# A change to a kernel

A Trainium2 kernel in raw Bass. Each change is traced through the code before it is run; then its result is given, and at the end why.

## The inputs

The reference program's inputs, by name, type and shape:

~~~text
x: float32 [6250, 256]
src: int32 [200000]
dst: int32 [200000]
L0_gnn_W1: float32 [256, 512]
L0_gnn_a_src1: float32 [4, 128]
L0_gnn_a_dst1: float32 [4, 128]
L0_gnn_b1: float32 [512]
L0_gnn_prelu_w: float32 []
L0_gnn_W2: float32 [512, 256]
L0_gnn_a_src2: float32 [1, 256]
L0_gnn_a_dst2: float32 [1, 256]
L0_gnn_b2: float32 [256]
L0_mix_wq: float32 [256, 256]
L0_mix_wk: float32 [256, 256]
L0_mix_wv: float32 [256, 256]
L0_mix_wo: float32 [256, 256]
L0_mix_bo: float32 [256]
L0_mix_ln_k_g: float32 [64]
L0_mix_ln_k_b: float32 [64]
L0_mix_ln_v_g: float32 [64]
L0_mix_ln_v_b: float32 [64]
L0_ffn_Wg: float32 [256, 8]
L0_ffn_bg: float32 [8]
L0_ffn_W1: float32 [8, 256, 1024]
L0_ffn_b1: float32 [8, 1024]
L0_ffn_W2: float32 [8, 1024, 256]
L0_ffn_b2: float32 [8, 256]
~~~

## The kernel

This version passes the check below. Parts that the changes do not touch are left out, as marked.

~~~python
from contextlib import ExitStack
import concourse.bass as bass
from concourse import mybir
ALU = mybir.AluOpType
ACT = mybir.ActivationFunctionType
F32 = mybir.dt.float32
I32 = mybir.dt.int32
BF16 = mybir.dt.bfloat16
AX_X = mybir.AxisListType.X
P = 128
N = 6250
D = 256
DK = D // P
NT = -(-N // P)
NP = NT * P
LAST = N - (NT - 1) * P
U = 7
TRIPS = NT // U
UPARTS = ((0, 4), (4, U))
assert TRIPS * U == NT
EDGES = 200000
TPS = 2
# ... lines 23 to 26 left out
HEADS1 = 4
F1 = 512
MIX_HEADS = 8
HD = 64
EPS = 1e-5
SLOPE = 0.2
# ... lines 33 to 37 left out
SP = SJ * P
CS = 10
# ... lines 40 to 42 left out
GROUP = 4
CGROUPS = CT // GROUP
BLOCK_ROW = 2 * TPS * P + 2
HALF_ROW = 264
ROW1 = 2 * HALF_ROW
ROW2 = HALF_ROW
# ... lines 49 to 53 left out
NEXP = 8
# ... lines 55 to 57 left out
class Memory:
    program = None
    def __init__(self, nc, ctx, stage):
        self.nc, self.ctx, self.stage = nc, ctx, stage
        self.sems = []
        self.starts = []
        Memory.program = Memory.program or ctx
    def sb(self, name, shape, dt=F32):
        return self.ctx.enter_context(self.nc.sbuf_tensor(f"{self.stage}_{name}", shape, dt))
    def ps(self, name, shape, dt=F32):
        return self.ctx.enter_context(self.nc.psum_tensor(f"{self.stage}_{name}", shape, dt))
    def swdge_sem(self, name):
        self.sems.append(self.program.enter_context(self.nc.semaphore(f"{self.stage}_{name}")))
        return self.sems[-1]
    def sem(self, name, starts=0):
        self.sems.append(self.ctx.enter_context(self.nc.semaphore(f"{self.stage}_{name}")))
        self.starts.append((self.sems[-1], starts))
        return self.sems[-1]
    def clear_semaphores(self):
        with self.nc.Block() as block:
            @block.sync
            def _(sp):
                for sem in self.sems:
                    sp.sem_clear(sem)
                for sem, starts in self.starts:
                    if starts:
                        sp.sem_inc(sem, starts)
def after(engine, sem, n):
    engine.wait_ge(sem, n + 1)
def part_of(j):
    return 0 if j < UPARTS[0][1] else 1
def spread(ap, axis, n):
    shape = list(ap.shape)
    return ap.unsqueeze(axis).to_broadcast(shape[:axis] + [n] + shape[axis:])
def by_head(ap, heads, f):
    parts = ap.shape[-1] // HALF_ROW
    of = ap.rearrange("p (a c) -> p a c", a=parts)[:, :, 0:heads * (f + 1)]
    return of.rearrange("p a (h f) -> p a h f", h=heads)
def constants(nc, k):
    with nc.sbuf_tensor("node_i", [P, NT], I32) as node_i, nc.sbuf_tensor("count_i", [P, P], I32) as count_i, nc.Block() as block:
        @block.gpsimd
        def _(pool):
            nc.gpsimd.memset(k["ident"][:, :], 0.0)
            nc.gpsimd.memset(k["ones"][:, :], 1.0)
            nc.gpsimd.memset(k["zeros"][:, :], 0.0)
            nc.gpsimd.iota(node_i[:, :], [[P, NT]], base=0, channel_multiplier=1)
            nc.gpsimd.iota(count_i[:, :], [[1, P]], base=0, channel_multiplier=0)
            pool.drain()
            nc.gpsimd.affine_select(out=k["ident"][:, :], in_=k["ident"][:, :], compare_op=ALU.not_equal, fill=1.0,
                                    base=0, pattern=[[-1, P]], channel_multiplier=1)
            nc.gpsimd.tensor_copy(k["node"][:, :], node_i[:, :])
            nc.gpsimd.tensor_copy(k["count"][:, :], count_i[:, :])
def first_pass(nc, k, d):
    with ExitStack() as ctx:
# ... lines 112 to 114 left out
        avec = m.sb("avec", [P, 2 * HEADS1, P])
        aprod = m.sb("aprod", [P, HEADS1, P])
# ... lines 117 to 125 left out
        h_out = m.sb("h_out", [P, U, ROW1])
# ... lines 127 to 156 left out
        through = m.sb("through", [P, 2, SJ, TPS])
# ... lines 158 to 160 left out
        pH = m.ps("pH", [P, 2, F1])
# ... lines 162 to 168 left out
        XPARTS = [(c, min(c + XP, NT)) for c in range(0, NT, XP)]
# ... lines 170 to 172 left out
        weights_in = m.sem("weights_in")
        weights_ready = m.sem("weights_ready")
        stats_done = m.sem("stats_done")
        root_done = m.sem("root_done")
        normed = m.sem("normed")
        turned = m.sem("turned")
        turned_out = m.sem("turned_out")
        multiplied = m.sem("multiplied")
        h_copied = m.sem("h_copied")
        a_copied = m.sem("a_copied")
        row_ready = m.sem("row_ready")
        tails_cleared = m.sem("tails_cleared")
# ... lines 185 to 205 left out
        with nc.Block() as block:
# ... lines 207 to 236 left out
                        sp.dma_start(d["h1"].rearrange("(t p) c -> p t c", p=P)[:, tiles, :], h_out[:, lo:hi, :]).then_inc(stored[s], 16)
# ... lines 238 to 243 left out
            def _(pool):
                nc.gpsimd.iota(window_i[:, :], [[1, NW]], base=1, channel_multiplier=0)
                pool.drain()
                nc.gpsimd.tensor_copy(window[:, :], window_i[:, :])
                pool.drain()
                pool.sem_inc(window_ready, 1)
                pool.wait_ge(run_row_ready, 1)
                pool.indirect_dma_start(run_i[:, :], None, d["dst"].rearrange("(r c) -> r c", c=C),
                                        bass.IndirectOffsetOnAxis(ap=row_i[:, 0:1], axis=0)).then_inc(run_in, 16)
                pool.wait_ge(walk_ready, 1)
                for j in range(SJ):
                    pool.indirect_dma_start(edges[:, j, :], None, d["edges"],
                                            bass.IndirectOffsetOnAxis(ap=etile_i[:, j:j + 1], axis=0)).then_inc(edges_in, 16)
# ... lines 257 to 286 left out
            def _(dve):
# ... lines 288 to 308 left out
                def attention_weights():
                    dve.wait_ge(weights_in, 16 * WLOADS)
                    for kk in range(DK):
                        for s in range(2):
                            nc.vector.tensor_tensor(aprod[:, :, :], w1[:, kk, :].rearrange("p (h f) -> p h f", f=P),
                                                    avec[:, s * HEADS1:(s + 1) * HEADS1, :], ALU.mult)
                            dve.drain()
                            nc.vector.tensor_reduce(wa[:, kk, s * HEADS1:(s + 1) * HEADS1], aprod[:, :, :], AX_X, ALU.add)
                            dve.drain()
                    dve.sem_inc(weights_ready, 1)
# ... lines 319 to 331 left out
                def norm(t):
# ... lines 333 to 354 left out
                    nc.vector.tensor_scalar(diag[:, :], k["ident"][:, 0:NW], rowend[:, 0:1], None, ALU.mult).then_inc(ends_ready, 1)
# ... lines 356 to 404 left out
                def copy_table(q):
# ... lines 406 to 408 left out
                    to = (meta[:, 0, steps, :], meta[:, 1, steps, :], index[:, steps, :])[n]
# ... lines 410 to 434 left out
                    nc.vector.tensor_copy(k["attn1"][:, t, :], pA[:, t % 2, 0:2 * HEADS1]).then_inc(a_copied, 1)
# ... lines 436 to 440 left out
            def _(pe):
                def turn(t):
                    pe.wait_ge(normed, t + 1)
                    for kk in range(DK):
                        last = nc.tensor.transpose(pT[:, t % 2, kk * P:(kk + 1) * P], xn[:, t % U, kk * P:(kk + 1) * P],
                                                   k["ident"][:, :])
                    last.then_inc(turned, 1)
# ... lines 448 to 453 left out
                        nc.tensor.transpose(turned_w, at_window[:, :], k["ident"][:, :]).then_inc(windows_turned, 1)
# ... lines 455 to 487 left out
def walk_pass(nc, k, d, layer, H, A, F, attn, acc, table):
    HP = H // A
    FH = F // H
    OUT = HP * (FH + 2)
    WIDE = OUT + HP
    RS = 2 if H > 1 else 3
# ... lines 494 to 496 left out
    HA = H - 1 if H > 1 else H
    RK = H * (CT + 1)
    SPREAD = 3 * 2 * H
    AHEAD = RS * CS
# ... lines 501 to 504 left out
    with ExitStack() as ctx:
# ... lines 506 to 512 left out
        goal = m.sb("goal", [P, CS, 3, 2 * H], BF16)
        resets = m.sb("resets", [RK, 2, 2, P])
        through = m.sb("through", [1, 2, 2, H, CT + 1])
# ... lines 516 to 532 left out
        if mixing:
# ... lines 534 to 558 left out
            pS = m.ps("pS", [P, 2, P])
# ... lines 560 to 585 left out
        peak = pC[:, 196:196 + RK]
# ... lines 587 to 594 left out
        rows_in = [m.swdge_sem(f"rows_in{r}") for r in range(RS)]
# ... lines 596 to 610 left out
        weights_ready = m.sem("weights_ready")
# ... lines 612 to 615 left out
        multiplied = m.sem("multiplied", starts=AHEAD)
# ... lines 617 to 647 left out
        with nc.Block() as block:
            @block.sync
            def _(sp):
# ... lines 651 to 658 left out
                def load_goals(n, i, r):
                    sp.wait_ge(tables_in[r % IS], tables_of(i, r))
                    sp.sem_inc(part_seen, 1)
                    at = windows_of(mybir.EngineType.SP, r)
                    for s in range(CS):
                        sp.dma_start(goal[:, s, :, :], target[:, at[s], :, :]).then_inc(goals_in, 16)
                def load_resets(n, r):
                    of = d["resets"].rearrange("s u w e -> (s u) (w e)")
# ... lines 667 to 674 left out
                def mix_loads():
# ... lines 676 to 681 left out
                    for s in range(2):
                        rows = slice(s * HD, (s + 1) * HD)
# ... lines 684 to 738 left out
            def _(pool):
                def gather(c, i, r):
                    pool.wait_ge(index_in[r % TS], index_of(i, r))
                    for s in range(CS):
                        pool.wait_ge(multiplied, c * CS + s + 1)
                        pool.sem_inc(index_seen, 1)
                        for t in range(s * TPS, (s + 1) * TPS):
                            pool.indirect_dma_start(ring[:, r % RS, t, :], None, table,
                                                    bass.IndirectOffsetOnAxis(ap=index[:, r % TS, t:t + 1], axis=0)).then_inc(rows_in[r % RS], 16)
                loop(gather)(pool)
            @block.scalar
            def _(act):
# ... lines 751 to 760 left out
                def scale(c, i, r, s):
                    act.wait_ge(weights_ready, c + 1)
                    for t in range(s * TPS, (s + 1) * TPS):
                        for h in range(HA):
                            at = h // HP * HALF_ROW + h % HP * (FH + 1)
# ... lines 766 to 786 left out
            def _(pe):
# ... lines 788 to 801 left out
                    nc.tensor.transpose(terms_t, best[:, :, :].rearrange("p h t -> p (h t)"), k["ident"][:, :]).then_inc(best_turned, 1)
# ... lines 803 to 805 left out
                    nc.tensor.matmul(ends_ahead, ahead_max[:, P - 1:P], k["ident"][0:RK, 0:RK], start=True, stop=True)
                    nc.tensor.matmul(ends_back, back_max[:, 0:1], k["ident"][0:RK, 0:RK], start=True, stop=True).then_inc(ends_out, 1)
# ... lines 808 to 873 left out
                    nc.tensor.transpose(peak, full_max[:, :], k["ident"][0:RK, 0:RK]).then_inc(peaks_turned, 1)
                def multiply(c, i, r, s):
# ... lines 876 to 915 left out
            def _(dve):
# ... lines 917 to 947 left out
                def normalise(t):
                    dve.wait_ge(rooted, t + 1)
                    nc.vector.reciprocal(srec[:, :], sroot[:, :])
                    dve.drain()
                    if t >= 1:
                        dve.wait_ge(sums_taken, t)
                    nc.vector.tensor_tensor(kvn[:, :].rearrange("p (h e) -> p h e", e=HD), pKV[:, :].rearrange("p (h e) -> p h e", e=HD),
                                            spread(srec[:, :], 2, HD), ALU.mult).then_inc(kv_normed, 1)
                def mean_of_outer():
# ... lines 957 to 959 left out
                        nc.vector.tensor_tensor(diag[:, :], pR[:, D + q * P:D + (q + 1) * P], k["ident"][:, :], ALU.mult)
# ... lines 961 to 971 left out
                    for q in range(2):
                        for s in range(2):
                            rows = slice(s * HD, (s + 1) * HD)
# ... lines 975 to 1013 left out
                def terms(n, i, r):
# ... lines 1015 to 1018 left out
                    own = terms_of(r).rearrange("p (t a) h -> p a h t", a=A)
# ... lines 1020 to 1067 left out
                def ratios(n, i, r):
# ... lines 1069 to 1071 left out
                    if HA < H:
                        at = HA // HP * HALF_ROW + HA % HP * (FH + 1) + FH
                        nc.vector.tensor_copy(weight_k, ring[:, r % RS, :, at])
                        dve.drain()
                def scale(c, i, r, g):
                    if HA < H:
                        at = HA // HP * HALF_ROW + HA % HP * (FH + 1)
                        rows = ring[:, r % RS, g * GROUP:(g + 1) * GROUP, at:at + FH]
                        nc.vector.tensor_tensor(rows, rows, spread(weight_k[:, g * GROUP:(g + 1) * GROUP], 2, FH), ALU.mult).then_inc(dve_scaled, 1)
                def add(c, i, r, s, w):
# ... lines 1082 to 1084 left out
                    to = acc[:, w, :, :]
# ... lines 1086 to 1096 left out
                def chunk(c, i, r):
# ... lines 1098 to 1101 left out
                    at = windows_of(mybir.EngineType.DVE, r)
# ... lines 1103 to 1136 left out
                    if n:
                        ratios(*n)
                        hits(*n, 0)
                        scale(*n, 0)
                    add(c, i, r, 8, at[8])
                    add(c, i, r, 9, at[9])
# ... lines 1143 to 1150 left out
                gaps(0, 0, 0)
                hits(0, 0, 0, 0)
                ratios(0, 0, 0)
# ... lines 1154 to 1206 stand in the diff
    with ExitStack() as ctx:
# ... lines 1208 to 1348 stand in the diff
        PICKS = 4
        base = m.sb("base", [P, 3, U, D])
        rows = m.sb("rows", [P, 3, U, ROW2])
# ... lines 1352 to 1360 left out
        wg = m.sb("wg", [P, DK, NEXP])
        bg = m.sb("bg", [P, NEXP])
# ... lines 1363 to 1370 left out
        valid = m.sb("valid", [P, NT])
        tri = m.sb("tri", [P, P])
        before = m.sb("before", [P, NT, NEXP])
        total = m.sb("total", [P, NT, NEXP])
# ... lines 1375 to 1387 left out
        empty = m.sb("empty", [P, TT])
        pT = m.ps("pT", [P, 2, 512])
        pG = m.ps("pG", [P, 2, 512])
# ... lines 1391 to 1396 stand in the diff
        self_weighed = m.sem("self_weighed")
        self_added = m.sem("self_added")
        x1_ready = m.sem("x1_ready")
# ... lines 1400 to 1415 left out
        gate_ready = m.sem("gate_ready")
        gate_stored = m.sem("gate_stored")
        m.clear_semaphores()
# ... lines 1419 to 1427 stand in the diff
                        sp.wait_ge(self_added, (g - 2) * U)
                        sp.wait_ge(y_ready, (g - 2) * U)
                        sp.wait_ge(x1_stored[g % 3], 16 * (g // 3))
                    sp.dma_start(base[:, g % 3, :, :], d["base"].rearrange("(t p) c -> p t c", p=P)[:, tiles, :]).then_inc(base_in[g % 3], 16)
                    sp.dma_start(rows[:, g % 3, :, :], d["h2"].rearrange("(t p) c -> p t c", p=P)[:, tiles, :]).then_inc(base_in[g % 3], 16)
                def store_x1(g):
                    sp.wait_ge(x1_ready, (g + 1) * U)
                    if g < TRIPS - 1:
# ... lines 1436 to 1439 left out
                                     base[:, g % 3, 0:U - 1, :]).then_inc(x1_stored[g % 3], 16)
                        sp.dma_start(d["out"][(NT - 1) * P:N, :], base[0:LAST, g % 3, U - 1, :]).then_inc(x1_stored[g % 3], 16)
                def store_y(g):
# ... lines 1443 to 1448 stand in the diff
                    if g >= 1:
                        store_y(g - 1)
                    if g + 2 < TRIPS:
                        load_rows(g + 2)
                store_y(TRIPS - 1)
                sp.wait_ge(gate_ready, 1)
                sp.dma_start(d["y"].rearrange("(t p) c -> p t c", p=P)[:, :, D:], gate[:, :, :]).then_inc(gate_stored, 16)
                for q in range(3):
                    sp.wait_ge(x1_stored[q], 16 * (len(range(q, TRIPS, 3)) + (q == (TRIPS - 1) % 3)))
                for q in range(2):
                    sp.wait_ge(y_stored[q], 16 * len(range(q, TRIPS, 2)))
                sp.wait_ge(gate_stored, 16)
            @block.gpsimd
            def _(pool):
                nc.gpsimd.memset(tri[:, :], 1.0)
                pool.drain()
                nc.gpsimd.affine_select(out=tri[:, :], in_=tri[:, :], compare_op=ALU.is_gt, fill=0.0,
                                        base=0, pattern=[[1, P]], channel_multiplier=-1)
                pool.drain()
                pool.sem_inc(tri_ready, 1)
                for t in range(NT):
                    g, j = t // U, t % U
                    pool.wait_ge(self_weighed, t + 1)
                    nc.gpsimd.tensor_tensor(base[:, g % 3, j, :], rows[:, g % 3, j, 0:D], base[:, g % 3, j, :], ALU.add).then_inc(self_added, 1)
            @block.scalar
            def _(act):
                def root(g):
                    tiles = slice(g * U, (g + 1) * U)
                    act.wait_ge(stats_done, g + 1)
                    nc.scalar.activation(half[:, tiles], var[:, tiles], ACT.Sqrt, bias=eps[:, 0:1]).then_inc(root_done, 1)
                def norm(t):
# ... lines 1480 to 1485 left out
                    nc.scalar.activation(y[:, g % 2, j, :], base[:, g % 3, j, :], ACT.Identity, bias=shift[:, t:t + 1],
                                         scale=rstd[:, t:t + 1]).then_inc(y_ready, 1)
                def copy_turned(t):
# ... lines 1489 to 1491 left out
                    nc.scalar.copy(yT[:, t % 2, :, :].rearrange("p k n -> p (k n)"), pT[:, t % 2, 0:D]).then_inc(yT_ready, 1)
                def weigh(t):
                    g, j = t // U, t % U
# ... lines 1495 to 1500 stand in the diff
                for g in range(TRIPS):
                    norm(g * U)
                    norm(g * U + 1)
                    for j in range(U):
                        copy_turned(g * U + j)
                        if j + 2 < U:
                            norm(g * U + j + 2)
                        if g + 2 < TRIPS:
                            weigh((g + 2) * U + j)
                        if j == 2 and g + 1 < TRIPS:
                            root(g + 1)
                act.wait_ge(gap_ready, 1)
                nc.scalar.activation(best[:, :], best[:, :], ACT.Exp).then_inc(gap_done, 1)
            @block.tensor
            def _(pe):
                pe.wait_ge(loads_in, 48)
                def turn(t):
                    g, j = t // U, t % U
                    pe.wait_ge(y_ready, t + 1)
                    if t >= 2:
                        pe.wait_ge(yT_ready, t - 1)
                    for kk in range(DK):
                        last = nc.tensor.transpose(pT[:, t % 2, kk * P:(kk + 1) * P], y[:, g % 2, j, kk * P:(kk + 1) * P], k["ident"][:, :])
                    last.then_inc(y_turned, 1)
# ... lines 1525 to 1547 left out
            def _(dve):
                nc.vector.memset(eps[:, :], EPS)
                nc.vector.memset(ones_row[:, :], 1.0)
                def residual(g):
# ... lines 1552 to 1554 left out
                        nc.vector.scalar_tensor_tensor(out=base[:, g % 3, j, :], in0=acc[:, t, 0, 0:D], scalar=k["rdenom"][:, t, 0:1],
                                                       in1=base[:, g % 3, j, :], op0=ALU.mult, op1=ALU.add).then_inc(x1_ready, 1)
# ... lines 1557 to 1562 left out
                    nc.vector.tensor_tensor(half[:, tiles], stats[:, tiles, 1], stats[:, tiles, 4], ALU.subtract)
# ... lines 1564 to 1574 left out
                    nc.vector.scalar_tensor_tensor(out=shift[:, tiles], in0=mean[:, tiles], scalar=-0.5, in1=rstd[:, tiles],
                                                   op0=ALU.mult, op1=ALU.mult).then_inc(scale_ready, 1)
                def keep_logits(g):
# ... lines 1578 to 1583 stand in the diff
                for g in range(1, TRIPS):
                    residual(g)
# ... lines 1586 to 1588 left out
                keep_logits(TRIPS - 2)
                keep_logits(TRIPS - 1)
# ... lines 1591 to 1593 left out
                for s, to in enumerate((first, second)):
                    nc.vector.tensor_reduce(top[:, s, :], logits[:, :, :], AX_X, ALU.max)
                    dve.drain()
                    nc.vector.tensor_tensor(code[:, :, :], logits[:, :, :], spread(top[:, s, :], 2, NEXP), ALU.is_equal)
                    dve.drain()
                    nc.vector.tensor_tensor(code[:, :, :], code[:, :, :], spread(rank8[:, :], 1, NT), ALU.mult)
# ... lines 1600 to 1608 left out
                nc.vector.tensor_tensor(best[:, :], top[:, 1, :], top[:, 0, :], ALU.subtract).then_inc(gap_ready, 1)
                nc.vector.tensor_tensor(work[:, :, :], first[:, :, :], second[:, :, :], ALU.add)
                dve.drain()
                nc.vector.tensor_tensor(work[:, :, :], work[:, :, :], spread(valid[:, :], 2, NEXP), ALU.mult).then_inc(chosen, 1)
# ... lines 1613 to 1698 left out
def expert_pass(nc, k, d):
    HC = HID // P
    SX = 6
    SZ = 2
    with ExitStack() as ctx:
        m = Memory(nc, ctx, "expert")
        w1 = m.sb("w1", [P, NEXP, DK, HID])
        w2 = m.sb("w2", [P, NEXP, HC, D])
        b1 = m.sb("b1", [P, NEXP, HC])
        b2 = m.sb("b2", [P, NEXP, D])
        xin = m.sb("xin", [P, SX, YROW])
        total = m.sb("total", [P, SZ, D])
# ... lines 1711 to 1715 left out
        pH = m.ps("pH", [P, 2, 512])
        pG = m.ps("pG", [P, HC, P])
        pO = m.ps("pO", [P, 2, 512])
        bias_in = m.sem("bias_in")
        weights_in = [m.sem(f"weights_in{e}") for e in range(NEXP)]
        experts_in = m.sem("experts_in")
        x_in = [m.swdge_sem(f"x_in{j}") for j in range(SX)]
        x_turned = m.sem("x_turned")
# ... lines 1724 to 1733 left out
        m.clear_semaphores()
        with nc.Block() as block:
            @block.sync
            def _(sp):
                sp.dma_start(b1[:, :, :], d["fb1_t"]).then_inc(bias_in, 16)
                for e in range(NEXP):
                    if e == 1:
                        sp.wait_ge(x_turned, 2)
                    if e >= 2:
                        sp.wait_ge(weights_in[e - 1], 32)
                        sp.sem_inc(experts_in, 1)
                    sp.dma_start(w1[:, e, :, :], d["fw1"][e].rearrange("(k p) h -> p k h", p=P)).then_inc(weights_in[e], 16)
                    sp.dma_start(w2[:, e, :, :], d["fw2"][e].rearrange("(c p) o -> p c o", p=P)).then_inc(weights_in[e], 16)
                    if e == 0:
                        sp.dma_start(b2[:, :, :], d["fb2"].partition_broadcast(P)).then_inc(bias_in, 16)
                        sp.wait_ge(weights_in[e], 32)
                        sp.sem_inc(experts_in, 1)
                sp.wait_ge(weights_in[NEXP - 1], 32)
                sp.sem_inc(experts_in, 1)
            @block.gpsimd
            def _(pool):
                def gather_tokens(t):
                    if t >= SX:
                        pool.wait_ge(x_turned, t - SX + 1)
                        pool.wait_ge(total_ready, t - SX + 1)
                    pool.indirect_dma_start(xin[:, t % SX, :], None, d["y"],
                                            bass.IndirectOffsetOnAxis(ap=k["token_in"][:, t:t + 1], axis=0)).then_inc(x_in[t % SX], 16)
                def gather_totals(t):
                    if t >= 1:
                        pool.wait_ge(total_stored[(t - 1) % SZ], 16 * ((t - 1) // SZ + 1))
                    pool.indirect_dma_start(total[:, t % SZ, :], None, d["out"],
                                            bass.IndirectOffsetOnAxis(ap=k["token_in"][:, t:t + 1], axis=0)).then_inc(total_in[t % SZ], 16)
                def scatter_totals(t):
                    pool.wait_ge(total_ready, t + 1)
                    pool.indirect_dma_start(d["out"], bass.IndirectOffsetOnAxis(ap=k["token_out"][:, t:t + 1], axis=0),
                                            total[:, t % SZ, :], None, bounds_check=N - 1, oob_is_err=False).then_inc(total_stored[t % SZ], 16)
# ... lines 1770 to 1779 left out
            def _(act):
                act.wait_ge(bias_in, 32)
                for t in range(TT):
                    e = act.value_load(k["expert"][0:1, t:t + 1], min_val=0, max_val=NEXP - 1)
                    act.wait_ge(pre_turned, t + 1)
                    if t >= 1:
                        act.wait_ge(down_done, t)
                    for c in range(HC):
                        nc.scalar.activation(hT[:, c, :], pG[:, c, :], ACT.Gelu, bias=b1[:, e, c:c + 1]).then_inc(h_ready, 1)
            @block.vector
            def _(dve):
                dve.wait_ge(bias_in, 32)
                def copy_tokens(t):
                    dve.wait_ge(x_turned, t + 1)
# ... lines 1794 to 1796 left out
                def copy_pre(t):
# ... lines 1798 to 1800 left out
                    nc.vector.tensor_copy(pre[:, :], pH[:, :, :].rearrange("p a b -> p (a b)")).then_inc(pre_ready, 1)
# ... lines 1802 to 1825 left out
            def _(pe):
# ... lines 1827 to 1831 left out
                        last = nc.tensor.transpose(pX[:, kk * P:(kk + 1) * P], xin[:, t % SX, kk * P:(kk + 1) * P], k["ident"][:, :])
# ... lines 1833 to 1845 left out
                def turn(t):
                    pe.wait_ge(pre_ready, t + 1)
                    for c in range(HC):
                        last = nc.tensor.transpose(pG[:, c, :], pre[:, c * P:(c + 1) * P], k["ident"][:, :])
                    last.then_inc(pre_turned, 1)
# ... lines 1851 to 1870 left out
def build_program(nc, d, until=99):
    with ExitStack() as ctx:
        Memory.program = ctx
        m = Memory(nc, ctx, "all")
        k = dict(
            ident=m.sb("ident", [P, P]), ones=m.sb("ones", [P, P]), zeros=m.sb("zeros", [P, 1]),
            node=m.sb("node", [P, NT]), count=m.sb("count", [P, P]),
            attn1=m.sb("attn1", [P, NT, 2 * HEADS1]), attn2=m.sb("attn2", [P, NT, 2]))
        def scratch(name, shape, dt=F32):
            return nc.dram_tensor(f"s_{name}", shape, dt, kind="Internal").ap()
        d["h1"] = scratch("h1", [NP, ROW1])
        d["h2"] = scratch("h2", [NP, ROW2])
# ... lines 1883 to 1892 left out
        first_pass(nc, k, d)
        with nc.sbuf_tensor("acc1", [P, NT, 2, 2 * P + 4], F32) as acc:
# ... lines 1895 to 1908 stand in the diff
    import numpy as np
    g = {n: np.asarray(v) for n, v in inputs.items()}
    dst, src = g["dst"].astype(np.int32, copy=False), g["src"].astype(np.int32, copy=False)
# ... lines 1912 to 1914 left out
    block = TPS * P
    edges = np.concatenate([dst_ext[0:EP:block, None], dst_ext[1:EP + 1].reshape(BLOCKS, block),
                            dst_ext[block + 1::block, None], src_pad.reshape(BLOCKS, block)], axis=1)
    valid = np.ones((P, NT), np.float32)
    valid[LAST:, NT - 1] = 0.0
    c = np.ascontiguousarray
    return {
        "x": np.concatenate([g["x"], np.zeros((NP - N, D), np.float32)]),
        "dst": c(dst_ext[1:EP + 1]), "edges": c(edges), "valid": valid,
# ... lines 1924 to 1944 left out
~~~

## The check

Each version is built for the chip and then run in the instruction-level simulator with its race detector on. The run must end, and the outputs must be finite and agree with the reference within bounds. A version can fail by a data race, a semaphore race, a deadlock, NaN or inf, wrong values, a read of memory that it has not written, or a refusal by the build. The simulator fills memory that was never written with NaN and refuses most reads of bytes that still belong to an earlier tile.

## Change 1, to the kernel above

~~~diff
--- before.py
+++ after.py
@@ -1154,53 +1154,48 @@
                 scale(0, 0, 0, 0)
                 dve.wait_ge(acc_cleared, 1)
                 loop(chunk)(dve)
-def self_weights(nc, k, layer, H, A, F, attn, acc):
-    with ExitStack() as ctx:
-        m = Memory(nc, ctx, f"share{layer}")
-        total = m.sb("total", [P, NT, H])
-        peak = m.sb("peak", [P, NT, H])
-        some = m.sb("some", [P, NT, H])
-        logit = m.sb("logit", [P, NT, H])
-        own = m.sb("own", [P, NT, H])
-        logit_ready = m.sem("logit_ready")
-        own_ready = m.sem("own_ready")
-        m.clear_semaphores()
-        with nc.Block() as block:
-            @block.vector
-            def _(dve):
-                def leaky(ap):
-                    nc.vector.scalar_tensor_tensor(out=ap, in0=ap, scalar=SLOPE, in1=ap, op0=ALU.mult, op1=ALU.max)
-                source, goal = attn[:, :, 0:H], attn[:, :, H:2 * H]
-                HP, FH = H // A, F // H
-                for h in range(H):
-                    at = h % HP * (FH + 1) + FH
-                    nc.vector.tensor_copy(total[:, :, h], acc[:, :, h // HP, at])
-                    nc.vector.tensor_copy(peak[:, :, h], acc[:, :, h // HP, HP * (FH + 1) + h % HP])
-                dve.drain()
-                nc.vector.tensor_scalar(some[:, :, :], total[:, :, :], 0.0, None, ALU.is_gt)
-                nc.vector.tensor_tensor(peak[:, :, :], peak[:, :, :], source, ALU.subtract)
-                nc.vector.tensor_tensor(logit[:, :, :], source, goal, ALU.add)
-                dve.drain()
-                nc.vector.tensor_tensor(peak[:, :, :], peak[:, :, :], some[:, :, :], ALU.mult)
-                leaky(logit[:, :, :])
-                dve.drain()
-                nc.vector.tensor_tensor(peak[:, :, :], peak[:, :, :], source, ALU.add)
-                dve.drain()
-                nc.vector.tensor_tensor(peak[:, :, :], peak[:, :, :], goal, ALU.add)
-                dve.drain()
-                leaky(peak[:, :, :])
-                dve.drain()
-                nc.vector.tensor_tensor(logit[:, :, :], logit[:, :, :], peak[:, :, :], ALU.subtract).then_inc(logit_ready, 1)
-                dve.wait_ge(own_ready, 1)
-                nc.vector.tensor_tensor(total[:, :, :], total[:, :, :], own[:, :, :], ALU.add)
-                dve.drain()
-                nc.vector.reciprocal(k["rdenom"][:, :, 0:H], total[:, :, :])
-                dve.drain()
-                nc.vector.tensor_tensor(k["self_share"][:, :, 0:H], own[:, :, :], k["rdenom"][:, :, 0:H], ALU.mult)
-            @block.scalar
-            def _(act):
-                act.wait_ge(logit_ready, 1)
-                nc.scalar.activation(own[:, :, :], logit[:, :, :], ACT.Exp).then_inc(own_ready, 1)
+class SelfWeights:
+    def __init__(self, m, H):
+        self.total, self.peak, self.some, self.logit, self.own = (
+            m.sb(f"share_{n}", [P, NT, H]) for n in ("total", "peak", "some", "logit", "own"))
+        self.logit_ready = m.sem("logit_ready")
+        self.own_ready = m.sem("own_ready")
+        self.share_ready = m.sem("share_ready")
+    def on_vector(self, nc, dve, k, H, A, F, attn, acc):
+        total, peak, some, logit, own = self.total, self.peak, self.some, self.logit, self.own
+        def leaky(ap):
+            nc.vector.scalar_tensor_tensor(out=ap, in0=ap, scalar=SLOPE, in1=ap, op0=ALU.mult, op1=ALU.max)
+        source, goal = attn[:, :, 0:H], attn[:, :, H:2 * H]
+        HP, FH = H // A, F // H
+        for h in range(H):
+            at = h % HP * (FH + 1) + FH
+            nc.vector.tensor_copy(total[:, :, h], acc[:, :, h // HP, at])
+            nc.vector.tensor_copy(peak[:, :, h], acc[:, :, h // HP, HP * (FH + 1) + h % HP])
+        dve.drain()
+        nc.vector.tensor_scalar(some[:, :, :], total[:, :, :], 0.0, None, ALU.is_gt)
+        nc.vector.tensor_tensor(peak[:, :, :], peak[:, :, :], source, ALU.subtract)
+        nc.vector.tensor_tensor(logit[:, :, :], source, goal, ALU.add)
+        dve.drain()
+        nc.vector.tensor_tensor(peak[:, :, :], peak[:, :, :], some[:, :, :], ALU.mult)
+        leaky(logit[:, :, :])
+        dve.drain()
+        nc.vector.tensor_tensor(peak[:, :, :], peak[:, :, :], source, ALU.add)
+        dve.drain()
+        nc.vector.tensor_tensor(peak[:, :, :], peak[:, :, :], goal, ALU.add)
+        dve.drain()
+        leaky(peak[:, :, :])
+        dve.drain()
+        nc.vector.tensor_tensor(logit[:, :, :], logit[:, :, :], peak[:, :, :], ALU.subtract).then_inc(self.logit_ready, 1)
+        dve.wait_ge(self.own_ready, 1)
+        nc.vector.tensor_tensor(total[:, :, :], total[:, :, :], own[:, :, :], ALU.add)
+        dve.drain()
+        nc.vector.reciprocal(k["rdenom"][:, :, 0:H], total[:, :, :])
+        dve.drain()
+        nc.vector.tensor_tensor(k["self_share"][:, :, 0:H], own[:, :, :], k["rdenom"][:, :, 0:H], ALU.mult).then_inc(self.share_ready, 1)
+        dve.drain()
+    def on_scalar(self, nc, act):
+        act.wait_ge(self.logit_ready, 1)
+        nc.scalar.activation(self.own[:, :, :], self.logit[:, :, :], ACT.Exp).then_inc(self.own_ready, 1)
 def finish_layer1(nc, k, d, acc):
     NB = F1 // P
     HP = HEADS1 // 2
@@ -1208,141 +1203,160 @@
         m = Memory(nc, ctx, "finish1")
         w2 = m.sb("w2", [P, NB, D + 2])
         avec = m.sb("avec", [P, 2, D])
-        aprod = m.sb("aprod", [P, NB, D])
+        aprod = m.sb("aprod", [P, 2, NB, D])
         bias = m.sb("bias", [P, F1])
         slope = m.sb("slope", [P, 1])
-        rows = m.sb("rows", [P, U, ROW1])
+        rows = m.sb("rows", [P, 2, U, ROW1])
         own = m.sb("own", [P, 2, NB, P])
         norm = m.sb("norm", [P, 2, NB, P])
         pos = m.sb("pos", [P, 2, NB, P])
         neg = m.sb("neg", [P, 2, NB, P])
         z = m.sb("z", [P, 2, NB, P])
-        h_out = m.sb("h_out", [P, U, ROW2])
+        h_out = m.sb("h_out", [P, 2, U, ROW2])
         pS = m.ps("pS", [P, 2, 512])
         pH = m.ps("pH", [P, 2, 512])
+        share = SelfWeights(m, HEADS1)
         weights_in = m.sem("weights_in")
         weights_ready = m.sem("weights_ready")
-        rows_in = [m.sem("rows_in0"), m.sem("rows_in1")]
-        normed = m.sem("normed", starts=1)
-        turned = m.sem("turned", starts=1)
-        pos_ready = m.sem("pos_ready", starts=1)
-        z_ready = m.sem("z_ready", starts=1)
-        multiplied = m.sem("multiplied", starts=1)
-        h_copied = m.sem("h_copied", starts=1)
-        h_stored = [m.sem("h_stored0"), m.sem("h_stored1")]
-        h_free = [m.sem("h_free0", starts=1), m.sem("h_free1", starts=1)]
+        bias_in = m.sem("bias_in")
+        slope_ready = m.sem("slope_ready")
+        tails_cleared = m.sem("tails_cleared")
+        rows_in = [[m.sem(f"rows_in{b}{s}") for s in range(2)] for b in range(2)]
+        neg_scaled = m.sem("neg_scaled")
+        own_added = m.sem("own_added")
+        normed = m.sem("normed")
+        turned = m.sem("turned")
+        parts_ready = m.sem("parts_ready")
+        z_ready = m.sem("z_ready")
+        multiplied = m.sem("multiplied")
+        h_copied = m.sem("h_copied")
+        h_stored = [[m.sem(f"h_stored{b}{s}") for s in range(2)] for b in range(2)]
         m.clear_semaphores()
         with nc.Block() as block:
             @block.sync
             def _(sp):
-                loads = [(w2[:, :, 0:D], d["w2"].rearrange("(b p) c -> p b c", p=P)), (avec[:, 0:1, :], d["a_src2"].partition_broadcast(P)),
-                         (avec[:, 1:2, :], d["a_dst2"].partition_broadcast(P)), (slope[:, :], d["prelu_w"].partition_broadcast(P)),
-                         (bias[:, :], d["b1"].partition_broadcast(P))]
-                for to, of in loads:
+                def load_rows(g):
+                    for s, (lo, hi) in enumerate(UPARTS):
+                        if g >= 2:
+                            sp.wait_ge(own_added, (g - 2) * U + hi)
+                        sp.dma_start(rows[:, g % 2, lo:hi, :], d["h1"].rearrange("(t p) c -> p t c", p=P)[:, g * U + lo:g * U + hi, :]
+                                     ).then_inc(rows_in[g % 2][s], 16)
+                for to, of in ((bias[:, :], d["b1"].partition_broadcast(P)), (slope[:, :], d["prelu_w"].partition_broadcast(P))):
+                    sp.dma_start(to, of).then_inc(bias_in, 16)
+                load_rows(0)
+                for to, of in ((w2[:, :, 0:D], d["w2"].rearrange("(b p) c -> p b c", p=P)), (avec[:, 0:1, :], d["a_src2"].partition_broadcast(P)),
+                               (avec[:, 1:2, :], d["a_dst2"].partition_broadcast(P))):
                     sp.dma_start(to, of).then_inc(weights_in, 16)
-                def load_rows(i, s):
-                    lo, hi = UPARTS[s]
-                    sp.dma_start(rows[:, lo:hi, :], d["h1"].rearrange("(t p) c -> p t c", p=P)[:, bass.ds(i * U + lo, hi - lo), :]
-                                 ).then_inc(rows_in[s], 16)
-                load_rows(0, 0)
-                load_rows(0, 1)
-                def trip(i, more):
+                load_rows(1)
+                for g in range(TRIPS):
                     for s, (lo, hi) in enumerate(UPARTS):
-                        after(sp, h_copied, i * U + hi)
-                        sp.dma_start(d["h2"].rearrange("(t p) c -> p t c", p=P)[:, bass.ds(i * U + lo, hi - lo), :],
-                                     h_out[:, lo:hi, :]).then_inc(h_stored[s], 16)
-                        if more:
-                            load_rows(i + 1, s)
-                        sp.wait_ge(h_stored[s], 16 * (i + 1))
-                        sp.sem_inc(h_free[s], 1)
-                with sp.Fori(0, TRIPS - 1) as i:
-                    trip(i, True)
-                trip(TRIPS - 1, False)
+                        sp.wait_ge(h_copied, g * U + hi)
+                        sp.dma_start(d["h2"].rearrange("(t p) c -> p t c", p=P)[:, g * U + lo:g * U + hi, :],
+                                     h_out[:, g % 2, lo:hi, :]).then_inc(h_stored[g % 2][s], 16)
+                    if g + 2 < TRIPS:
+                        load_rows(g + 2)
+                for b in range(2):
+                    for s in range(2):
+                        sp.wait_ge(h_stored[b][s], 16 * len(range(b, TRIPS, 2)))
+            @block.gpsimd
+            def _(pool):
+                for t in range(NT):
+                    pool.wait_ge(neg_scaled, t + 1)
+                    if t >= 2:
+                        pool.wait_ge(multiplied, t - 1)
+                    nc.gpsimd.tensor_tensor(z[:, t % 2, :, :].rearrange("p b n -> p (b n)"), neg[:, t % 2, :, :].rearrange("p b n -> p (b n)"),
+                                            pos[:, t % 2, :, :].rearrange("p b n -> p (b n)"), ALU.add).then_inc(z_ready, 1)
             @block.vector
             def _(dve):
-                nc.vector.memset(h_out[:, :, D + 1:], 0.0)
-                dve.wait_ge(weights_in, 16 * 5)
-                for s in range(2):
-                    nc.vector.tensor_tensor(aprod[:, :, :], w2[:, :, 0:D], spread(avec[:, s, :], 1, NB), ALU.mult)
-                    dve.drain()
-                    nc.vector.tensor_reduce(w2[:, :, D + s], aprod[:, :, :], AX_X, ALU.add)
-                    dve.drain()
-                nc.vector.tensor_scalar(slope[:, :], slope[:, :], -1.0, None, ALU.mult)
-                dve.drain()
-                dve.sem_inc(weights_ready, 1)
-                def add_own(i, t, j):
-                    dve.wait_ge(rows_in[part_of(j)], 16 * (i + 1))
+                def add_own(t):
+                    g, j = t // U, t % U
+                    if j in (0, UPARTS[0][1]):
+                        dve.wait_ge(rows_in[g % 2][part_of(j)], 16 * (g // 2 + 1))
+                    if t >= 2:
+                        dve.drain()
                     for h in range(HEADS1):
                         at = h // HP * HALF_ROW + h % HP * (P + 1)
-                        nc.vector.scalar_tensor_tensor(out=own[:, j % 2, h, :], in0=rows[:, j, at:at + P], scalar=k["self_share"][:, bass.ds(t, 1), h],
-                                                       in1=bias[:, h * P:(h + 1) * P], op0=ALU.mult, op1=ALU.add)
-                def normalise(i, t, j):
-                    b = j % 2
-                    after(dve, turned, i * U + max(j - 1, 0))
+                        last = nc.vector.scalar_tensor_tensor(out=own[:, t % 2, h, :], in0=rows[:, g % 2, j, at:at + P], scalar=k["self_share"][:, t, h:h + 1],
+                                                              in1=bias[:, h * P:(h + 1) * P], op0=ALU.mult, op1=ALU.add)
+                    last.then_inc(own_added, 1)
+                def normalise(t):
+                    if t >= 2:
+                        dve.wait_ge(turned, t - 1)
+                    dve.wait_ge(own_added, t + 1)
                     for h in range(HEADS1):
                         at = h % HP * (P + 1)
-                        last = nc.vector.scalar_tensor_tensor(out=norm[:, b, h, :], in0=acc[:, t, h // HP, at:at + P],
-                                                              scalar=k["rdenom"][:, bass.ds(t, 1), h], in1=own[:, b, h, :],
+                        last = nc.vector.scalar_tensor_tensor(out=norm[:, t % 2, h, :], in0=acc[:, t, h // HP, at:at + P],
+                                                              scalar=k["rdenom"][:, t, h:h + 1], in1=own[:, t % 2, h, :],
                                                               op0=ALU.mult, op1=ALU.add)
                     last.then_inc(normed, 1)
-                def prelu(i, t, j):
-                    after(dve, pos_ready, t + 1)
-                    after(dve, multiplied, i * U + max(j - 1, 0))
-                    nc.vector.scalar_tensor_tensor(out=z[:, j % 2, :, :], in0=neg[:, j % 2, :, :], scalar=slope[:, 0:1],
-                                                   in1=pos[:, j % 2, :, :], op0=ALU.mult, op1=ALU.add).then_inc(z_ready, 1)
-                with dve.Fori(0, TRIPS) as i:
-                    for j in range(U):
-                        t = i * U + j
-                        if j == 0:
-                            add_own(i, t, 0)
-                        dve.drain()
-                        normalise(i, t, j)
-                        if j + 1 < U:
-                            add_own(i, t + 1, j + 1)
-                        if j:
-                            prelu(i, t - 1, j - 1)
-                    prelu(i, i * U + U - 1, U - 1)
+                def attention_weights():
+                    dve.wait_ge(weights_in, 16 * 3)
+                    for s in range(2):
+                        nc.vector.tensor_tensor(aprod[:, s, :, :], w2[:, :, 0:D], spread(avec[:, s, :], 1, NB), ALU.mult)
+                    dve.drain()
+                    for s in range(2):
+                        nc.vector.tensor_reduce(w2[:, :, D + s], aprod[:, s, :, :], AX_X, ALU.add)
+                    dve.drain()
+                    dve.sem_inc(weights_ready, 1)
+                nc.vector.memset(h_out[:, :, :, D + 1:], 0.0).then_inc(tails_cleared, 1)
+                dve.wait_ge(bias_in, 32)
+                nc.vector.tensor_scalar(slope[:, :], slope[:, :], -1.0, None, ALU.mult).then_inc(slope_ready, 1)
+                share.on_vector(nc, dve, k, HEADS1, 2, F1, k["attn1"], acc)
+                add_own(0)
+                normalise(0)
+                add_own(1)
+                attention_weights()
+                for t in range(1, NT):
+                    normalise(t)
+                    if t + 1 < NT:
+                        add_own(t + 1)
             @block.scalar
             def _(act):
-                act.wait_ge(weights_ready, 1)
-                def parts(i, t, j):
-                    after(act, turned, t + 1)
-                    after(act, z_ready, i * U + max(j - 1, 0))
-                    of = pS[:, j % 2, :].rearrange("p (b n) -> p b n", n=P)
-                    nc.scalar.activation(pos[:, j % 2, :, :], of, ACT.Relu)
-                    nc.scalar.activation(neg[:, j % 2, :, :], of, ACT.Relu, scale=-1.0).then_inc(pos_ready, 1)
-                def copy_out(i, t, j):
-                    after(act, multiplied, t + 1)
-                    act.wait_ge(h_free[part_of(j)], i + 1)
-                    nc.scalar.copy(k["attn2"][:, t, :], pH[:, j % 2, D:D + 2])
-                    nc.scalar.copy(h_out[:, j, 0:D + 1], pH[:, j % 2, 0:D + 1]).then_inc(h_copied, 1)
-                with act.Fori(0, TRIPS) as i:
-                    for j in range(U):
-                        parts(i, i * U + j, j)
-                        if j:
-                            copy_out(i, i * U + j - 1, j - 1)
-                    copy_out(i, i * U + U - 1, U - 1)
+                share.on_scalar(nc, act)
+                act.wait_ge(slope_ready, 1)
+                act.wait_ge(tails_cleared, 1)
+                def parts(t):
+                    act.wait_ge(turned, t + 1)
+                    if t >= 2:
+                        act.wait_ge(z_ready, t - 1)
+                    nc.scalar.activation(pos[:, t % 2, :, :].rearrange("p b n -> p (b n)"), pS[:, t % 2, :], ACT.Relu)
+                    nc.scalar.activation(neg[:, t % 2, :, :].rearrange("p b n -> p (b n)"), pS[:, t % 2, :], ACT.Relu, scale=-1.0).then_inc(parts_ready, 1)
+                    nc.scalar.activation(neg[:, t % 2, :, :].rearrange("p b n -> p (b n)"), neg[:, t % 2, :, :].rearrange("p b n -> p (b n)"),
+                                         ACT.Copy, scale=slope[:, 0:1]).then_inc(neg_scaled, 1)
+                def copy_out(t):
+                    g, j = t // U, t % U
+                    act.wait_ge(multiplied, t + 1)
+                    if g >= 2 and j in (0, UPARTS[0][1]):
+                        act.wait_ge(h_stored[g % 2][part_of(j)], 16 * (g // 2))
+                    nc.scalar.copy(k["attn2"][:, t, :], pH[:, t % 2, D:D + 2])
+                    nc.scalar.copy(h_out[:, g % 2, j, 0:D + 1], pH[:, t % 2, 0:D + 1]).then_inc(h_copied, 1)
+                for t in range(NT):
+                    parts(t)
+                    if t >= 1:
+                        copy_out(t - 1)
+                copy_out(NT - 1)
             @block.tensor
             def _(pe):
+                def turn(t):
+                    pe.wait_ge(normed, t + 1)
+                    if t >= 2:
+                        pe.wait_ge(parts_ready, t - 1)
+                    for b in range(NB):
+                        last = nc.tensor.transpose(pS[:, t % 2, b * P:(b + 1) * P], norm[:, t % 2, b, :], k["ident"][:, :])
+                    last.then_inc(turned, 1)
+                def multiply(t):
+                    pe.wait_ge(z_ready, t + 1)
+                    if t >= 2:
+                        pe.wait_ge(h_copied, t - 1)
+                    for b in range(NB):
+                        last = nc.tensor.matmul(pH[:, t % 2, 0:D + 2], z[:, t % 2, b, :], w2[:, b, :], start=(b == 0), stop=(b == NB - 1))
+                    last.then_inc(multiplied, 1)
+                turn(0)
                 pe.wait_ge(weights_ready, 1)
-                def turn(i, t, j):
-                    after(pe, normed, t + 1)
-                    after(pe, pos_ready, i * U + max(j - 1, 0))
-                    for b in range(NB):
-                        last = nc.tensor.transpose(pS[:, j % 2, b * P:(b + 1) * P], norm[:, j % 2, b, :], k["ident"][:, :])
-                    last.then_inc(turned, 1)
-                def multiply(i, t, j):
-                    after(pe, z_ready, t + 1)
-                    after(pe, h_copied, i * U + max(j - 1, 0))
-                    for b in range(NB):
-                        last = nc.tensor.matmul(pH[:, j % 2, 0:D + 2], z[:, j % 2, b, :], w2[:, b, :], start=(b == 0), stop=(b == NB - 1))
-                    last.then_inc(multiplied, 1)
-                with pe.Fori(0, TRIPS) as i:
-                    for j in range(U):
-                        turn(i, i * U + j, j)
-                        if j:
-                            multiply(i, i * U + j - 1, j - 1)
-                    multiply(i, i * U + U - 1, U - 1)
+                for t in range(NT):
+                    if t + 1 < NT:
+                        turn(t + 1)
+                    multiply(t)
 def finish_layer2(nc, k, d, acc):
     with ExitStack() as ctx:
         m = Memory(nc, ctx, "finish2")
@@ -1391,6 +1405,7 @@
         pB = m.ps("pB", [P, 512])
         pC = m.ps("pC", [P, 512])
         pI = m.ps("pI", [P, 512])
+        share = SelfWeights(m, 1)
         loads_in = m.sem("loads_in")
         tri_ready = m.sem("tri_ready")
         base_in = [m.sem(f"base_in{q}") for q in range(3)]
@@ -1419,9 +1434,6 @@
         with nc.Block() as block:
             @block.sync
             def _(sp):
-                sp.dma_start(wg[:, :, :], d["wg"].rearrange("(k p) e -> p k e", p=P)).then_inc(loads_in, 16)
-                sp.dma_start(bg[:, :], d["bg"].partition_broadcast(P)).then_inc(loads_in, 16)
-                sp.dma_start(valid[:, :], d["valid"]).then_inc(loads_in, 16)
                 def load_rows(g):
                     tiles = slice(g * U, (g + 1) * U)
                     if g >= 3:
@@ -1443,6 +1455,9 @@
                     sp.wait_ge(y_ready, (g + 1) * U)
                     sp.dma_start(d["y"].rearrange("(t p) c -> p t c", p=P)[:, g * U:(g + 1) * U, 0:D], y[:, g % 2, :, :]).then_inc(y_stored[g % 2], 16)
                 load_rows(0)
+                sp.dma_start(wg[:, :, :], d["wg"].rearrange("(k p) e -> p k e", p=P)).then_inc(loads_in, 16)
+                sp.dma_start(bg[:, :], d["bg"].partition_broadcast(P)).then_inc(loads_in, 16)
+                sp.dma_start(valid[:, :], d["valid"]).then_inc(loads_in, 16)
                 load_rows(1)
                 for g in range(TRIPS):
                     store_x1(g)
@@ -1495,6 +1510,8 @@
                     act.wait_ge(base_in[g % 3], 32 * (g // 3 + 1))
                     row = rows[:, g % 3, j, 0:D]
                     nc.scalar.activation(row, row, ACT.Copy, scale=k["self_share"][:, t, 0:1]).then_inc(self_weighed, 1)
+                share.on_scalar(nc, act)
+                act.wait_ge(share.share_ready, 1)
                 for t in range(2 * U):
                     weigh(t)
                 root(0)
@@ -1578,6 +1595,7 @@
                     dve.wait_ge(gated, (g + 1) * U)
                     nc.vector.tensor_tensor(logits[:, g * U:(g + 1) * U, :], pG[:, g % 2, 0:U * NEXP].rearrange("p (t e) -> p t e", e=NEXP),
                                             spread(bg[:, :], 1, U), ALU.add).then_inc(logits_ready, 1)
+                share.on_vector(nc, dve, k, 1, 1, D, k["attn2"], acc)
                 residual(0)
                 scales(0)
                 dve.wait_ge(loads_in, 48)
@@ -1895,14 +1913,12 @@
             walk_pass(nc, k, d, 1, HEADS1, 2, F1, k["attn1"], acc, d["h1"])
             with nc.sbuf_tensor("self_share1", [P, NT, HEADS1], F32) as share, nc.sbuf_tensor("rdenom1", [P, NT, HEADS1], F32) as rdenom:
                 k.update(self_share=share, rdenom=rdenom)
-                self_weights(nc, k, 1, HEADS1, 2, F1, k["attn1"], acc)
                 finish_layer1(nc, k, d, acc)
         k.update(self_share=m.sb("self_share2", [P, NT, 1]), rdenom=m.sb("rdenom2", [P, NT, 1]),
                  token_in=m.sb("token_in", [P, TT], I32), token_out=m.sb("token_out", [P, TT], I32),
                  mix_weight=m.sb("mix_weight", [P, 2, NT]), expert=m.sb("expert", [1, TT], I32))
         with nc.sbuf_tensor("acc2", [P, NT, 1, D + 2], F32) as acc:
             walk_pass(nc, k, d, 2, 1, 1, D, k["attn2"], acc, d["h2"])
-            self_weights(nc, k, 2, 1, 1, D, k["attn2"], acc)
             finish_layer2(nc, k, d, acc)
         expert_pass(nc, k, d)
 def lay_out(inputs):
~~~

### Trace

1. Hunks in order.
 - `self_weights` becomes `SelfWeights`: five [P, NT, H] tiles, semaphores `logit_ready`, `own_ready`, `share_ready`, with a Vector half and a Scalar half.
 - `finish_layer1`: `aprod`, `rows` and `h_out` gain a doubled axis. The loops are unrolled over NT = 49 tiles (TRIPS = 7, U = 7). Slots go by `t % 2` and `g % 2`. GpSimd now writes `z`, and ScalarE scales `neg` by `slope`. Semaphores are renewed: `bias_in`, `slope_ready`, `tails_cleared`, `neg_scaled`, `own_added`, `parts_ready`, and 2x2 sets of `rows_in` and `h_stored`.
 - `finish_layer2`: `share` is created before the clear, the `wg`/`bg`/`valid` loads move after `load_rows(0)`, `on_scalar` plus a `share_ready` wait precede the weighing, and `on_vector` precedes `residual(0)`.
 - `build_program`: both `self_weights` calls go.

2. Space in finish 1, bytes per partition. acc1 takes 49·520·4 = 101,920, rows 2·7·528·4 = 29,568, h_out 14,784, aprod 8,192, the five tile pairs 20,480, w2 4,128, avec and bias 4,096, share 3,920, self_share and rdenom 1,568, and printed constants about 3,700. That is about 192,400 against about 212,800. Lines 1883 to 1892 are left out, but about 20 KB remains. `pS` and `pH` are two banks each.

3. `on_vector` order. Copies to `total` and `peak`, drain; `some`, `peak`, `logit`, drain; `peak` times `some` and leaky `logit`, drain; and so on to the subtraction with `logit_ready`. ScalarE waits 1, writes `own`, increments `own_ready`; the Vector engine waits 1 before reading it. The sum, reciprocal and product are separated by drains, and a last drain precedes any reader of `self_share` on the same engine. Both classes of semaphores are created before `m.clear_semaphores()`. With H = 1, A = 1 the columns are 256 and 257, inside acc2's D + 2 = 258.

4. Row loads. Does `load_rows(2)` overwrite rows still read? It waits `own_added >= 0*7 + 4` for part 0 and 7 for part 1, so tiles 0..3 and 4..6 have been read. The Vector wait `rows_in[0][0] >= 16` precedes those increments, so the second load cannot help meet the first wait. At g = 6 the wait is 16·4 = 64, after loads 0, 2, 4, 6. This is sound.

5. `own` and `norm`. `add_own(0)` follows `bias_in` 32, which is the full count of both loads. `normalise(0)` waits `own_added` 1 and reads slot 0. `add_own(2)` drains first, and `normalise(0)`, the last reader of slot 0, lies before that drain. `normalise(2)` waits `turned` 1, meaning `turn(0)` has read `norm[0]`. At t = 48 the waits are 47 and 49, and both are reached. Increments sit on the last of four instructions on one FIFO engine.

6. Weights. Both products go to separate halves of `aprod`, then a drain, both reductions into columns 256 and 257 of `w2`, then a drain and `weights_ready`. TensorE waits for it before the first `multiply`. SP reaches the three weight loads without any blocking wait, so the Vector wait of 48 is met.

7. `parts(t)` on ScalarE, the new three-instruction chain. First `pos` from `pS`. Then
 `activation(neg[:, t % 2...], pS[:, t % 2, :], ACT.Relu, scale=-1.0).then_inc(parts_ready, 1)`.
 Then, as the very next instruction,
 `activation(neg..., neg..., ACT.Copy, scale=slope[:, 0:1]).then_inc(neg_scaled, 1)`.
 The third reads all 512 columns of `neg` that the second writes. What orders them? At t = 0 the waits ahead are `turned` 1 only, plus `slope_ready` and `tails_cleared` earlier. None concerns the second instruction's completion. `parts_ready` is incremented by it, but its only waiter is `turn` on TensorE, with `parts_ready >= t - 1`. No `act.drain()` and no `act.wait_ge(parts_ready, t + 1)` stands between. At t = 2 the added wait is `z_ready` 1, about tile 0, again before the first of the three.

8. Does queue order suffice? The Trainium skill's VectorE page says that issue order and the pipeline flush do not make a same-engine read-after-write safe. It also reports a ScalarE accumulator output read stale by the next operation, and says the vendor's compiler treats such a pair as needing a semaphore. The ScalarE page says back-to-back ACTIVATEs overlap by about 93 ns. The second instruction's last columns may therefore still be on their way when the third starts. The kernel's own Vector code drains before in-place follow-ups such as `leaky(peak[:, :, :])`, and `normalise` waits on its own engine's `own_added`. The removed `parts` had two activations both reading only `pS`, so it had no such dependence. This pair is an unordered write and read of `neg` in every one of the 49 tiles.

9. GpSimd and `z`. The pool waits `neg_scaled` t + 1, which also covers `pos`, and from t = 2 `multiplied >= t - 1`, so `multiply(t-2)` has finished with the slot. `parts(t)` waits `z_ready >= t - 1` before overwriting `pos` and `neg`. All operands are in SBUF, legal for GpSimd. The sign is right: `slope` is negated, so `pos - w·relu(-x)`.

10. TensorE and PSUM. `turn(t)` waits `parts_ready >= t - 1`, which is incremented by the second reader of `pS`; the third does not touch PSUM. `multiply(t)` waits `h_copied >= t - 1`. Banks alternate, so TensorE and ScalarE are on opposite ones. The cycle turn(t+1), multiply(t), parts, copy_out advances: turn(1) needs `normed` 2 alone, and `multiply(0)` needs `z_ready` 1, which needs only turn(0). No deadlock appears.

11. Stores. `copy_out` at g = 2, j = 0 waits `h_stored[0][0] >= 16`, the store of trip 0; at g = 6 it waits 48. The final waits are 64 for b = 0 and 48 for b = 1, matching four and three stores. The tails reach the store through `tails_cleared`, ScalarE, then `h_copied`.

12. Finish 2. ScalarE runs `on_scalar`, then waits `share_ready` 1 before `weigh`. The Vector engine waits only for `own_ready`, so there is no cycle. The moved loads still total 48. Lines 1400 to 1415 are left out and no name clash can be judged there.

13. Weighing. Slots, counts and banks close. What stays open is step 7: ScalarE's in-place scaling of `neg` reads what its preceding instruction writes with nothing ordering the two, present on every schedule from tile 0. The forecast is a data race on `neg`, reported before stale values could show as wrong numbers. The remaining doubt is whether the detector treats consecutive ScalarE instructions as ordered.

Verdict before the run: it fails with a data race (chance of passing: 17 in 100).

### Result

The version failed with a data race.

~~~text
RaceCondition: Single-core race (core 0)
READ(finish1_neg) without proper synchronization with prior op WRITE(finish1_neg) which is Activation instruction #5394, but this READ is only synchronized with Activation instructions through #5392.
Prior Instruction I-50050 : ACT Activation out=[dt.float32@finish1_neg_set:[[1024, 128], [1, 512]]] in=[dt.float32@finish1_pS_set:[[1024, 128], [1, 512]], 0, -1, 0] func=ActivationFunctionType.Relu  update:S[finish1_parts_ready]++1
Current Instruction I-50051 : ACT Activation out=[dt.float32@finish1_neg_set:[[1024, 128], [1, 512]]] in=[dt.float32@finish1_neg_set:[[1024, 128], [1, 512]], 0, dt.float32@finish1_slope_set:[[1, 128], [1, 1]], 0] func=ActivationFunctionType.Copy  update:S[finish1_neg_scaled]++1
~~~

## Trying a fix

Step 7 found this fault. The message's prior write, I-50050, is the Relu with scale -1.0 that increments `parts_ready`; the current read, I-50051, is the Copy that increments `neg_scaled`. ScalarE is known complete only through #5392, while the write is #5394. A wait on `parts_ready` for t + 1 between them is missing.

~~~diff
--- before.py
+++ after.py
@@ -1322,4 +1322,5 @@
                     nc.scalar.activation(pos[:, t % 2, :, :].rearrange("p b n -> p (b n)"), pS[:, t % 2, :], ACT.Relu)
                     nc.scalar.activation(neg[:, t % 2, :, :].rearrange("p b n -> p (b n)"), pS[:, t % 2, :], ACT.Relu, scale=-1.0).then_inc(parts_ready, 1)
+                    act.wait_ge(parts_ready, t + 1)
                     nc.scalar.activation(neg[:, t % 2, :, :].rearrange("p b n -> p (b n)"), neg[:, t % 2, :, :].rearrange("p b n -> p (b n)"),
                                          ACT.Copy, scale=slope[:, 0:1]).then_inc(neg_scaled, 1)
~~~

The second activation of `parts(t)` makes the count t + 1 on completion, so the new wait orders its write of `neg` before the in-place read. The increment comes from an instruction already issued, so no cycle arises, and `turn` waits on lower counts only. The other consecutive ScalarE pairs printed in finish 1 write separate tiles, and neither reads what the other writes. What remains is a fault hidden behind this one, in finish 1 after tile 0 or in the left-out parts of finish 2. Chance of passing: 77 in 100.

The patched version passed the check.

The run confirms that the added wait on `parts_ready` removes the reported race and that no further fault shows in the simulator; the patched version was not run on a chip. The patch cures the fault: the in-place copy now starts after the Relu it reads has completed. It gives up the overlap of these two activations in each tile. The printed lines of finish 1 show no other place to mend.

## Why change 1 failed

Queue order on ScalarE or VectorE does not order a read after a write. The message applies this rule to ScalarE; the VectorE page of the Trainium skill states it from trn2 measurements for Vector pairs and for a ScalarE accumulator output that the next operation reads. Before the change, Vector did the scaling in `prelu`, behind `after(dve, pos_ready, t + 1)`. On a chip the copy reads from column 0 on, so whether it would meet stale columns there is open (not run).

The trace in hindsight. The forecast before the first run was right, by the right cause: steps 7 and 8 decide the case, and both hold. Step 7's list of earlier waits leaves out `logit_ready` in `on_scalar`, which does not order the pair either.

Step 10 is too narrow in two places. `turn(1)` does not need `normed` 2 alone: TensorE waits for `weights_ready` ahead of it. The first `z_ready` does not need only `turn(0)`: ScalarE waits for `logit_ready`, `slope_ready` and `tails_cleared` before `parts(0)`. None of these closes a cycle, since the Vector engine makes all four increments before `normalise(1)`.

Steps 2 and 12 rested partly on left-out lines and said so. The result settles the doubt in step 13: the detector does not treat consecutive ScalarE instructions as ordered. The pass of the patched version also settles, for the simulator, the deadlock question of step 10; the space question of step 2 was settled when change 1 was built.

To carry over. When an instruction off TensorE reads what an earlier instruction of the same engine writes, as an in-place follow-up does, check that a drain or a wait that covers the writer's completion stands between the two. A semaphore that only another engine waits on does not order them, unless the reading engine in turn waits for something that comes after that wait.
